# A change to a kernel

A Trainium2 kernel in raw Bass for eight cores. Each change is traced through the code before it is run; then its result is given, and at the end why.

## The inputs

From the reference program:

~~~python
kernel_name = 'mk_decoder_preln_d1_seqx_r8_67efe1'
~~~

The reference program's inputs, by name, type and shape, before any split over the cores:

~~~text
x: float32 [8, 256, 128]
ctx_1024: float32 [8, 256, 128]
mask_SxS2_ff0: float32 [256, 256]
L0_attn_qk_w: float32 [128, 256]
L0_attn_qk_b: float32 [256]
L0_attn_v_w: float32 [128, 128]
L0_attn_cproj_w: float32 [128, 128]
L0_attn_resid_gain: float32 [1, 16, 1, 1]
L0_attn_skip_gain: float32 [1, 16, 1, 1]
L0_attn_centre_gain: float32 [1, 16, 1, 1]
L0_xattn_qkv_base_w: float32 [384, 384]
L0_xattn_qkv_spline_w: float32 [384, 384, 8]
L0_xattn_qkv_scaler: float32 [384, 384]
L0_xattn_out_base_w: float32 [128, 128]
L0_xattn_out_spline_w: float32 [128, 128, 8]
L0_xattn_out_scaler: float32 [128, 128]
L0_ffn_w_gate: int32 [384, 128]
L0_ffn_w_up: int32 [384, 128]
L0_ffn_w_down: int32 [128, 384]
~~~

## The kernel

This version passes the check below. Parts that the changes do not touch are left out, as marked.

~~~python
from contextlib import ExitStack
import numpy as np
import concourse.bass as bass
from concourse import mybir
from concourse.alu_op_type import AluOpType as ALU
ACT = mybir.ActivationFunctionType
F32 = mybir.dt.float32
F32R = mybir.dt.float32r
BF16 = mybir.dt.bfloat16
I32 = mybir.dt.int32
AX = mybir.AxisListType
CORES, S, D, H = 8, 256, 128, 16
P = 128
NT = S // P
HD = D // H
HL = 4
HG = H // HL
FIRST_ADDED = 2
HALVES = 2
ROWS = P // HL
QROWS = 3 * HD
KROWS = QROWS + 2
NB = 8
KP = NB + 1
FT = 3
LEAST = -3.0e38
NEG = -1.0e30
EPS = 1e-5
H_GRID = 0.4
SCALE = 1.0 / float(np.sqrt(HD))
RSQRT_MAGIC = float(0x5F3759DF)
CUBIC = 3.0 / 8.0
RSQRT_SCALE = -0.5 * CUBIC**3
PLANE_ORDER = [k + n for k in range(NB // 2) for n in (0, NB // 2)]
def constants():
# ... lines 36 to 53 left out
    blocks = np.tile(np.repeat(np.eye(HG), P, axis=1), (2, 1))
# ... lines 55 to 70 left out
    def by_tile(a):
        a = np.tile(np.repeat(a, 2, axis=1).T, (H, 1)).reshape(P, NT, 1, P)
        return np.concatenate([a * SCALE, a], axis=2)
# ... lines 74 to 80 left out
COL, COLS, CAUSAL, SEL, ROPE, UNIFORM, BLOCKS = constants()
NCOL = COLS.shape[1]
class Event:
    def __init__(self, sem, per=1, unit=1):
        self.sem, self.per, self.unit = sem, per, unit
    def at(self, t, n=None):
        return (t * self.per + (self.per if n is None else n)) * self.unit
def build(nc, a, out):
    with ExitStack() as ctx:
        def sb(name, shape, dt=F32):
            return ctx.enter_context(nc.sbuf_tensor(name, shape, dt))
        def sem(name):
            return ctx.enter_context(nc.semaphore(name))
        def event(name, per=1, unit=1):
            return Event(sem(name), per, unit)
        def await_(eng, ev, t, n=None):
            eng.wait_ge(ev.sem, ev.at(t, n))
        banks = [ctx.enter_context(nc.psum_tensor(f"bank{n}", [P, 512], F32)) for n in range(8)]
# ... lines 99 to 101 left out
        def col(name):
            c = S + P + COL[name]
            return first[:, c:c + 1]
# ... lines 105 to 134 left out
        def kan_w(n, c):
            return spl[:, n, c] if c < NB else base[:, n]
# ... lines 137 to 158 left out
        def keep_clock(pe, n, bank):
            for _ in range(n):
                nc.tensor.matmul(bank[:], ident_b[:], causal_b[:, 0].unsqueeze(1).broadcast_to([P, HG, P]),
                                 start=True, stop=True, skip_group_check=True)
        def warm_up(pe, n, bank):
            for _ in range(n):
                nc.tensor.matmul(bank[:], idle_in[:, 0:P], idle_in[:], start=True, stop=True, skip_group_check=True)
        def keep_clock_beside(pe, n, bank, first_col):
            for _ in range(n):
                nc.tensor.matmul(bank[:, first_col:512], idle_in[:, 0:P], idle_in[:, first_col:512], start=False, stop=True, skip_group_check=True)
        class Norm:
# ... lines 170 to 179 left out
                def parts(t):
                    v = self.v[t]
                    return [v[:, 0:6], v[:, 6:8], v[:, 6:7], v[:, 7:8]] + [v[:, n:n + 1] for n in range(8, 15)]
# ... lines 183 to 221 left out
            def pe(self, pe, t):
                await_(pe, self.normed, t)
                nc.tensor.transpose(self.bank_of[t][:, 0:P], self.xn[t][:], ident).then_inc(self.turned.sem, 1)
            def act(self, act, t):
                await_(act, self.turned, t)
                nc.scalar.activation(self.xt[:, t], self.bank_of[t][:, 0:P], ACT.Copy, scale=RSQRT_SCALE).then_inc(self.out.sem, 1)
        probs = [sb(f"probs{n}", [P, NT * HG * P]) for n in range(2)]
        o_lane = [sb(f"o_lane{t}", [P, HL, P]) for t in range(NT)]
# ... lines 230 to 233 left out
        class Attention:
# ... lines 235 to 257 left out
            def turned(self, t, half):
                bank, c = self.turn_place[t][half]
                return bank[0:H // HALVES, c:c + P]
            def turn_max(self, t, half):
                heads = slice(half * H // HALVES, (half + 1) * H // HALVES)
                nc.tensor.transpose(self.turned(t, half), self.row_max[t][:, heads], ident).then_inc(self.m_turned.sem, 1)
            def act_split_max(self, act, t, half):
                await_(act, self.m_turned, t, half + 1)
                nc.scalar.activation(self.max_hi[t][half][:], self.turned(t, half), ACT.Copy, scale=self.sign).then_inc(self.m_hi.sem, 1)
            def dve_split_max(self, dve, t, half):
                await_(dve, self.m_hi, t, half + 1)
                nc.vector.scalar_tensor_tensor(out=self.max_lo[t][half][:], in0=self.turned(t, half), scalar=self.sign,
                                               in1=self.max_hi[t][half][:].bitcast(F32), op0=ALU.mult, op1=ALU.subtract).then_inc(self.m_lo.sem, 1)
            def sp_place_max(self, sp, t, half):
                lanes = P // HALVES
                for row, src, made in ((QROWS, self.max_hi[t][half], self.m_hi), (QROWS + 1, self.max_lo[t][half], self.m_lo)):
                    await_(sp, made, t, half + 1)
                    sp.dma_start(self.q_stack[half * lanes + row:(half + 1) * lanes:ROWS, t, :, :].bitcast(F32),
                                 src[:].bitcast(F32)).then_inc(self.m_placed[half].sem, 16)
            def turn_out(self, t):
                for lane in range(HL):
                    last = nc.tensor.transpose(self.out_banks[t][:, lane * P:(lane + 1) * P], self.o_lane[t][:, lane, :], ident)
                last.then_inc(self.o_turned.sem, 1)
            def dve_divide(self, dve, t):
                await_(dve, self.o_turned, t)
                o = self.out_banks[t][:].rearrange("p (l g r) -> p l g r", l=HL, g=HG)
                rsum = self.rsum[t][:].rearrange("p (l g) -> p l g", l=HL)
                nc.vector.reciprocal(rsum, o[:, :, :, HD]).then_inc(self.o_rsum.sem, 1)
                await_(dve, self.o_rsum, t)
                nc.vector.tensor_tensor(self.o_tok[t][:].rearrange("p (g l d) -> p l g d", g=HG, l=HL), o[:, :, :, 0:HD],
                                        rsum.unsqueeze(3).broadcast_to([P, HL, HG, HD]), ALU.mult).then_inc(self.o_norm.sem, 1)
            def pe_flip(self, pe, t):
                await_(pe, self.o_norm, t)
                nc.tensor.transpose(self.flip_banks[t][:, 0:P], self.o_tok[t][:], ident).then_inc(self.flipped.sem, 1)
            def act_flip_out(self, act, t):
                await_(act, self.flipped, t)
                nc.scalar.activation(self.o_feat[:, t], self.flip_banks[t][:, 0:P], ACT.Copy).then_inc(self.flipped_out.sem, 1)
        class SelfAttention(Attention):
            UNITS = [(0, 0, 0), (0, 1, 0), (1, 0, 1), (1, 0, 0), (1, 1, 1), (1, 1, 0)]
# ... lines 297 to 306 left out
            def max_blocks(self, t, part):
                ng = HG // (t + 1)
                return part * ng, ng
            def pe_max(self, pe, u):
                t, pair, part = self.maxed[u]
                g0, ng = self.max_blocks(t, part)
                n_keys = (t + 1) * P
                o = [bank[:].rearrange("p (g k) -> p g k", g=ng) for bank in self.max_banks[u % 2]]
                if u == 0 or self.maxed[u - 1][0] != t:
                    await_(pe, self.q_ready, t)
                    await_(pe, self.k_ready, t)
                if u >= 2:
                    pe.wait_ge(self.s_max.sem, 2 * (u - 1))
                elif u == 1:
                    await_(pe, self.q_ready, 1)
                for l in range(2):
                    nc.tensor.matmul(o[l][:, :, n_keys - P:n_keys], ident_b[:], causal_b[:, 0].unsqueeze(1).broadcast_to([P, ng, P]),
                                     start=True, stop=False, skip_group_check=True)
                for g in range(ng):
                    for l in range(2):
                        r = (2 * pair + l) * ROWS
                        last = nc.tensor.matmul(o[l][:, g, :].rearrange("p (t k) -> p t k", k=P), self.q_stack[r:r + QROWS, t, g0 + g, :],
                                                self.k_stack[r:r + QROWS, 0:t + 1, g0 + g, :], start=False, stop=(g == ng - 1), skip_group_check=True)
                        if g == ng - 1:
                            last.then_inc(self.s_ready.sem, 1)
            def dve_max(self, dve, u, l):
                t, pair, part = self.maxed[u]
                g0, ng = self.max_blocks(t, part)
                h = (2 * pair + l) * HG + g0
                dve.wait_ge(self.s_ready.sem, 2 * u + l + 1)
                o = self.max_banks[u % 2][l][:].rearrange("p (g k) -> p g k", g=ng)
                nc.vector.tensor_reduce(self.row_max[t][:, h:h + ng], o, AX.X, ALU.max, negate=True).then_inc(self.s_max.sem, 1)
            def pe_turn_max(self, pe, t, half):
                if t or half:
                    pe.wait_ge(self.m_lo.sem, t * HALVES + half)
                pe.wait_ge(self.s_max.sem, 2 * (2 if half else 1) if t == 0 else 2 * (6 if half else 4))
                self.turn_max(t, half)
            def bank_of(self, u, l):
                t, pair, kt = self.UNITS[u]
                return self.score_banks[t][0 if t == 0 or kt else 1][l]
            def probs_of(self, t, lane, kt):
                return self.probs[lane % 2][:, kt * HG * P:(kt + 1) * HG * P]
            def pe_masks(self, pe, u):
                t, pair, kt = self.UNITS[u]
                if t == 0 and pair:
                    await_(pe, self.e_done, 0)
                elif t and pair:
                    await_(pe, self.e_done, u - 2)
                elif t:
                    pe.wait_ge(self.s_max.sem, 10 if kt else 12)
                if kt == t:
                    for l in range(2):
                        nc.tensor.matmul(self.bank_of(u, l)[:].rearrange("p (g q) -> p g q", g=HG), ident_b[:],
                                         causal_b[:, 1].unsqueeze(1).broadcast_to([P, HG, P]), start=True, stop=False, skip_group_check=True)
            def pe_scores(self, pe, u):
                t, pair, kt = self.UNITS[u]
                await_(pe, self.m_placed[pair], t)
                for g in range(HG):
                    for l in range(2):
                        r = (2 * pair + l) * ROWS
                        o = self.bank_of(u, l)[:].rearrange("p (g q) -> p g q", g=HG)
                        last = nc.tensor.matmul(o[:, g, :], self.k_stack[r:r + KROWS, kt, g, :], self.q_stack[r:r + KROWS, t, g, :],
                                                start=(g == 0 and kt != t), stop=True, skip_group_check=True)
                        if g == HG - 1:
                            last.then_inc(self.e_ready.sem, 1)
            def act_exp(self, act, u):
                t, pair, kt = self.UNITS[u]
                done = {1: 1, 3: 3, 4: 5}.get(u, 0)
                for l in range(2):
                    await_(act, self.e_ready, u, l + 1)
                    if done or u == 5:
                        act.wait_ge(self.pv.sem, (done if u != 5 else 5) + l)
                    nc.scalar.activation(self.probs_of(t, 2 * pair + l, kt), self.bank_of(u, l)[:], ACT.Exp).then_inc(self.e_done.sem, 1)
            def pe_values(self, pe, t, pair):
                if pair == 0:
                    await_(pe, self.v_ready, t)
                await_(pe, self.e_done, (0 if t == 0 else 3) + pair * (t + 1))
                for l in range(2):
                    lane = 2 * pair + l
                    for kt in range(t + 1):
                        for g in range(HG):
                            last = nc.tensor.matmul(self.values_bank[g * ROWS:(g + 1) * ROWS, lane * P:(lane + 1) * P],
                                                    self.v_aug[:, kt, g * HL + lane, :],
                                                    self.probs_of(t, lane, kt).rearrange("p (g q) -> p g q", g=HG)[:, g, :],
                                                    start=(kt == 0), stop=(kt == t), tile_position=(0, g * ROWS), skip_group_check=True)
                    last.then_inc(self.pv.sem, 1)
            def act_values(self, act, t):
                act.wait_ge(self.pv.sem, HL * (t + 1))
                nc.scalar.activation(self.o_lane[t][:].rearrange("p l q -> p (l q)"), self.values_bank[:], ACT.Copy).then_inc(self.pv_out.sem, 1)
            def pe_turn_out(self, pe, t):
                await_(pe, self.pv_out, t)
                self.turn_out(t)
        class CrossAttention(Attention):
# ... lines 400 to 410 left out
            PARTS = 2
            def max_parts(self, lane):
                ng = HG // self.PARTS
                return [(lane * self.PARTS + n, n * ng, ng) for n in range(self.PARTS)]
            def pe_max(self, pe, t, lane, part=None, fill=0, bank=None):
                r = lane * ROWS
                for n, g0, ng in self.max_parts(lane) if part is None else [self.max_parts(lane)[part]]:
                    o = banks[n % 2][:].rearrange("p (g k) -> p g k", g=ng)
                    if lane == 0:
                        await_(pe, self.q_ready, n)
                        await_(pe, self.k_ready, n)
                    if n >= 2:
                        pe.wait_ge(self.s_max[t].sem, n - 1)
                    elif t:
                        pe.wait_ge(self.s_max[t - 1].sem, HL * self.PARTS - 1 + n)
                    for g in range(ng):
                        last = nc.tensor.matmul(o[:, g, :].rearrange("p (t k) -> p t k", k=P), self.q_stack[r:r + QROWS, t, g0 + g, :],
                                                self.k_stack[r:r + QROWS, 0:NT, g0 + g, :],
                                                start=(g == 0), stop=(g == ng - 1), skip_group_check=True)
                    last.then_inc(self.s_ready[t].sem, 1)
                    keep_clock(pe, fill, bank)
# ... lines 432 to 440 left out
            def pe_turn_max(self, pe, t, half):
                if half:
                    await_(pe, self.m_lo, t, half)
                pe.wait_ge(self.s_max[t].sem, HL * self.PARTS // HALVES * (half + 1))
                self.turn_max(t, half)
            def bank_of(self, lane, kt):
                return self.score_banks[(lane % 2) * NT + kt]
            def probs_of(self, lane, kt):
                return self.probs[lane % 2][:, kt * HG * P:(kt + 1) * HG * P]
            def pe_masks(self, pe, t, lane, key_tiles=range(NT), fill=0):
                free = t * HL + lane - 1
                if free >= 1:
                    pe.wait_ge(self.e_done.sem, free)
                warm_up(pe, fill, self.bank_of(lane, key_tiles[0]))
                for kt in key_tiles:
                    if self.added_by_dve(t, lane, kt):
                        continue
                    o = self.bank_of(lane, kt)[:].rearrange("p (g q) -> p g q", g=HG)
                    for half in range(2):
                        nc.tensor.matmul(o, ident_r[:], mask_k[:, half, kt, t * P:(t + 1) * P].unsqueeze(1).broadcast_to([P, HG, P]),
                                         start=(half == 0), stop=False, skip_group_check=True)
            def added_by_dve(self, t, lane, kt):
                return kt == NT - 1 and t * HL + lane >= FIRST_ADDED
            def pe_scores(self, pe, t, lane):
                await_(pe, self.m_placed[lane // (HL // HALVES)], t)
                for kt in reversed(range(NT)):
                    for g in range(HG):
                        for l in (lane, lane + 1):
                            r = l * ROWS
                            o = self.bank_of(l, kt)[:].rearrange("p (g q) -> p g q", g=HG)
                            added = self.added_by_dve(t, l, kt)
                            last = nc.tensor.matmul(o[:, g, :], self.k_stack[r:r + KROWS, kt, g, :], self.q_stack[r:r + KROWS, t, g, :],
                                                    start=(g == 0 and added), stop=True, skip_group_check=True)
                            if g == HG - 1 and added:
                                last.then_inc(self.unmasked.sem, 1)
                            if g == HG - 1 and kt == 0:
                                last.then_inc(self.e_ready.sem, 1)
            def dve_mask(self, dve, t, lane):
                n, kt = t * HL + lane - FIRST_ADDED, NT - 1
                await_(dve, self.unmasked, n)
                o = self.bank_of(lane, kt)[:].rearrange("p (g q) -> p g q", g=HG)
                nc.vector.tensor_tensor(o, o, mask_t[:, kt, t * P:(t + 1) * P].unsqueeze(1).broadcast_to([P, HG, P]), ALU.add).then_inc(self.mask_added.sem, 1)
            def act_exp(self, act, t, lane):
                n = t * HL + lane
                await_(act, self.e_ready, t, lane + 1)
                if n >= 2:
                    act.wait_ge(self.pv.sem, n - 1)
                for kt in range(NT):
                    if self.added_by_dve(t, lane, kt):
                        await_(act, self.mask_added, n - FIRST_ADDED)
                    last = nc.scalar.activation(self.probs_of(lane, kt), self.bank_of(lane, kt)[:], ACT.Exp)
                last.then_inc(self.e_done.sem, 1)
            def pe_values(self, pe, t, lane):
                n = t * HL + lane
                if lane == 0:
                    await_(pe, self.v_ready, NT - 1)
                await_(pe, self.e_done, t, lane + 1)
                if n:
                    pe.wait_ge(self.pv_out.sem, n)
                for kt in range(NT):
                    for g in range(HG):
                        last = nc.tensor.matmul(banks[6][g * ROWS:(g + 1) * ROWS, 0:P], self.v_aug[:, kt, g * HL + lane, :],
                                                self.probs_of(lane, kt).rearrange("p (g q) -> p g q", g=HG)[:, g, :],
                                                start=(kt == 0), stop=(kt == NT - 1), tile_position=(0, g * ROWS),
                                                skip_group_check=True)
                last.then_inc(self.pv.sem, 1)
            def act_values(self, act, t, lane):
                await_(act, self.pv, t, lane + 1)
                nc.scalar.activation(self.o_lane[t][:, lane, :], banks[6][:, 0:P], ACT.Copy).then_inc(self.pv_out.sem, 1)
            def pe_turn_out(self, pe, t):
                await_(pe, self.pv_out, t)
                self.turn_out(t)
        class Splines:
            def __init__(self, name, source, ready, groups, squares, shared=False, temps=None, planes=None):
                self.source, self.ready_in = source, ready
                self.groups, self.per = groups, 4 // groups
# ... lines 517 to 529 left out
            def at(self, i):
                return slice(i * self.per, (i + 1) * self.per)
            def act_tanh(self, act, t):
                act.wait_ge(*self.ready_in(t))
                nc.scalar.activation(self.planes[t][:, NB], self.source(t), ACT.Tanh, scale=0.5).then_inc(self.tanh_out.sem, 1)
            def act_fold(self, act, t, i):
                act.wait_ge(*self.ready_in(t))
                for k in range(4)[self.at(i)]:
                    last = nc.scalar.activation(self.u[t][:, k], self.source(t), ACT.Abs, bias=col(f"fold{k}"), scale=1.0 / H_GRID)
                last.then_inc(self.folded.sem, 1)
            def act_distance(self, act, t, i):
                u = self.u[t][:, self.at(i)]
                await_(act, self.folded, t, i + 1)
                nc.scalar.activation(u, u, ACT.Abs, bias=col("minus2")).then_inc(self.distance.sem, 1)
            def act_clip(self, act, t, i):
                u = self.u[t][:, self.at(i)]
                await_(act, self.distance, t, i + 1)
                for buf, reach in ((self.far, "plus2"), (self.near, "plus1")):
                    nc.scalar.activation(buf[t][:, self.at(i)], u, ACT.Relu, bias=col(reach), scale=-1.0).then_inc(self.clipped.sem, 1)
            def act_square(self, act, t, i):
                for n, buf in enumerate((self.far, self.near)):
                    await_(act, self.clipped, t, 2 * i + n + 1)
                    nc.scalar.activation(self.squares(t, i)[n], buf[t][:, self.at(i)], ACT.Square).then_inc(self.squared.sem, 1)
            def dve_silu(self, dve, t):
                await_(dve, self.tanh_out, t)
                nc.vector.scalar_tensor_tensor(out=self.planes[t][:, NB], in0=self.planes[t][:, NB], scalar=1.0, in1=self.source(t),
                                               op0=ALU.add, op1=ALU.mult).then_inc(self.silu.sem, 1)
            def dve_cubes(self, dve, t, i):
                far, near = self.far[t][:, self.at(i)], self.near[t][:, self.at(i)]
                far2, near2 = self.squares(t, i)
                await_(dve, self.squared, t, 2 * i + (2 if self.shared else 1))
                nc.vector.scalar_tensor_tensor(out=far, in0=far2, scalar=1.0 / 6.0, in1=far, op0=ALU.mult, op1=ALU.mult).then_inc(self.cubed.sem, 1)
                await_(dve, self.squared, t, 2 * i + 2)
                nc.vector.scalar_tensor_tensor(out=near2, in0=near2, scalar=4.0 / 6.0, in1=near, op0=ALU.mult, op1=ALU.mult).then_inc(self.cubed.sem, 1)
# ... lines 564 to 573 left out
            def pe_wait(self, pe, t, n):
                if n < NB:
                    await_(pe, self.masked, t, n + 1)
                else:
                    await_(pe, self.silu, t)
        norm1 = Norm("norm1", [banks[6], banks[7]])
        norm2 = Norm("norm2", [banks[0], banks[1]])
        norm3 = Norm("norm3", [banks[7], banks[5]])
        self_att = SelfAttention("self", [banks[0:2], banks[2:4]], [[banks[6:8]], [banks[0:2], banks[2:4]]], banks[5],
                                 [[(banks[4], (t * HALVES + half) * P) for half in range(HALVES)] for t in range(NT)],
                                 [banks[5], banks[1]], [banks[5], banks[1]])
        cross = CrossAttention("cross", banks[2:6], [[(banks[6 + t], half * P) for half in range(HALVES)] for t in range(NT)],
                               [banks[7], banks[2]], [banks[7], banks[3]])
        def in_banks(far2, near2):
            return lambda t, i: (far2[:].rearrange("p (k q) -> p k q", k=4), near2[:].rearrange("p (k q) -> p k q", k=4))
        def beside(bank):
            halves = [bank_[:].rearrange("p (n k q) -> p n k q", n=2, k=2) for bank_ in bank]
            return lambda t, i: (halves[i][:, 0], halves[i][:, 1])
        def in_planes(planes):
            return lambda t, i: (planes[t][:, 2 * i:2 * i + 2], planes[t][:, 4 + 2 * i:6 + 2 * i])
# ... lines 594 to 613 left out
        qk = sb("qk", [P, NT, 2 * P])
# ... lines 615 to 621 left out
        cos_done = event("cos_done")
        roped = event("roped")
        hi_done = event("hi_done")
        lo_done = event("lo_done")
        stacked = event("stacked", 2)
        kan_bank = [banks[4], banks[5]]
        kan_v = [banks[4][:, 2 * P:3 * P], banks[2][:, 0:P]]
        kan_v_done = event("kan_v_done")
        def shares_bank(t):
            return t == 0
        rot_bank = [banks[3], banks[3]]
        cross_stack_bank = [[banks[6], banks[7]], [banks[0], banks[1]]]
        def half_blocks(half):
            return slice(half * HG // 2, (half + 1) * HG // 2)
        def by_block(bank):
            return bank[:].rearrange("p (g t q) -> p t g q", g=HG // 2, t=NT)
        out_done = event("out_done")
        x3_added = event("x3_added")
# ... lines 640 to 650 left out
        with nc.Block() as block:
# ... lines 652 to 659 left out
                def load_splines(r, c):
                    sp.dma_start(spl[:, r, c * 4:c * 4 + 4].rearrange("p c o -> p (c o)"), a["spline"][:, r, c]).then_inc(ld_spl[r][c], 16)
# ... lines 662 to 683 left out
            def _(pool):
                for att in (self_att, cross):
                    nc.gpsimd.memset(att.v_aug[:], 0.0).then_inc(ones_set, 1)
                pool.wait_ge(ones_set, 2)
                for att in (self_att, cross):
                    nc.gpsimd.memset(att.v_aug[:, :, :, HD:HD + 1], 1.0).then_inc(ones_set, 1)
                pool.wait_ge(ld["first"], 16)
                pool.wait_ge(ld["bias"], 16)
# ... lines 692 to 699 left out
                def scale(r, c, dst, done):
                    pool.wait_ge(ld_spl[r][c // 4], 16)
                    nc.gpsimd.tensor_tensor(dst, spl[:, r, c], scaler[:, r], ALU.mult).then_inc(done, 1)
# ... lines 703 to 732 left out
            def _(act):
                def bias_high():
                    act.wait_ge(ld["first"], 16)
                    act.wait_ge(ld["bias"], 16)
                    nc.scalar.activation(bias_hl[:], bias, ACT.Copy, scale=col("bias_round")[0:2 * HG]).then_inc(bias_rounded, 1)
                    nc.scalar.activation(blocks_r[:], blocks, ACT.Copy).then_inc(blocks_cast, 1)
                def round_stack(s, t):
                    await_(act, projected, t, s + 1)
                    nc.scalar.activation(hi_scaled[s][t].rearrange("p g q -> p (g q)"), stack_bank[s][t][:], ACT.Copy,
                                         scale=col(("q_round", "k_round")[s])).then_inc(rounded.sem, 1)
                def values_out(t):
                    act.wait_ge(ones_set, 4)
                    await_(act, v_done, t)
                    nc.scalar.activation(self_att.v_aug[:, t, :, 0:HD], v_bank[t][:, 0:D].rearrange("p (h d) -> p h d", d=HD),
                                         ACT.Copy).then_inc(self_att.v_ready.sem, 1)
                def extra_to_sbuf():
                    await_(act, extra, 0)
                    nc.scalar.activation(extra_t[:].rearrange("p t q -> p (t q)"), extra_bank[:, 0:NT * P], ACT.Copy).then_inc(extra_out.sem, 1)
                def qk_to_sbuf(t):
                    await_(act, kan_done, t)
                    if shares_bank(t):
                        await_(act, kan_v_done, t)
                    nc.scalar.activation(qk[:, t], kan_bank[t][:, 0:2 * P], ACT.Copy).then_inc(kan_out.sem, 1)
                def v_to_sbuf(t):
                    await_(act, kan_v_done, t)
                    nc.scalar.activation(cross.v_aug[:, t, :, 0:HD], kan_v[t].rearrange("p (h d) -> p h d", d=HD), ACT.Copy).then_inc(cross.v_ready.sem, 1)
                def high(t):
                    await_(act, roped, t)
                    nc.scalar.activation(qk_hi[:, t], qk[:, t], ACT.Copy).then_inc(hi_done.sem, 1)
                def q_stack_out(half):
                    await_(act, stacked, half, 2)
                    nc.scalar.activation(cross.q_stack[:, :, half_blocks(half), :], by_block(cross_stack_bank[0][half]), ACT.Copy).then_inc(cross.q_ready.sem, 1)
                def load_splines(r, c):
                    act.dma_start(spl[:, r, c * 4:c * 4 + 4].rearrange("p c o -> p (c o)"), a["spline"][:, r, c]).then_inc(ld_spl[r][c], 16)
                def bring_silu():
                    nc.scalar.activation(silu_table[:], col("minus2"), ACT.Silu)
                def gate(t):
                    await_(act, gate_done, t)
                    nc.scalar.activation(h[t].rearrange("p f q -> p (f q)"), gate_bank[t][:, 0:FT * P], ACT.Silu).then_inc(silu_done.sem, 1)
# ... lines 772 to 794 left out
                self_att.act_exp(act, 1)
                await_(act, self_att.e_done, 1)
                ctx_kan.act_square(act, 0, 0)
                self_att.act_values(act, 0)
# ... lines 799 to 801 left out
                self_att.act_exp(act, 2)
                self_att.act_flip_out(act, 0)
                self_att.act_exp(act, 3)
                ctx_kan.act_clip(act, 1, 0)
                self_att.act_exp(act, 4)
                self_att.act_exp(act, 5)
                norm2.act(act, 0)
                act.wait_ge(ctx_kan.masked.sem, NB)
                ctx_kan.act_square(act, 1, 0)
                self_att.act_values(act, 1)
                ctx_kan.act_tanh(act, 1)
                x_kan.act_fold(act, 0, 0)
                self_att.act_flip_out(act, 1)
                x_kan.act_fold(act, 0, 1)
                for i in range(2):
                    x_kan.act_distance(act, 0, i)
# ... lines 818 to 828 left out
                for i in range(2):
                    x_kan.act_clip(act, 1, i)
                for i in range(2):
                    act.wait_ge(x_kan.masked.sem, 4 * (i + 1))
                    x_kan.act_square(act, 1, i)
                x_kan.act_tanh(act, 1)
                qk_to_sbuf(0)
                v_to_sbuf(0)
                high(0)
                qk_to_sbuf(1)
                high(1)
                v_to_sbuf(1)
                for half in range(2):
                    q_stack_out(half)
                for half in range(HALVES):
                    cross.act_split_max(act, 0, half)
                cross.act_exp(act, 0, 0)
                cross.act_exp(act, 0, 1)
                cross.act_values(act, 0, 0)
                cross.act_split_max(act, 1, 0)
                cross.act_exp(act, 0, 2)
                cross.act_values(act, 0, 1)
# ... lines 851 to 885 left out
            def _(pe):
                def bias_stack(s, t):
                    pe.wait_ge(bias_split, 1)
                    pe.wait_ge(blocks_cast, 1)
                    nc.tensor.matmul(stack_bank[s][t][:], bias_hl[:, s * P:(s + 1) * P], blocks_r[:],
                                     start=True, stop=False, skip_group_check=True)
# ... lines 892 to 899 left out
                def values(t):
                    pe.wait_ge(small_w, 1)
                    nc.tensor.matmul(v_bank[t][:, 0:2 * D], norm1.xt[:, t], wv2[:].rearrange("p n d -> p (n d)"), start=True, stop=True).then_inc(v_done.sem, 1)
                def extras():
                    pe.wait_ge(ld["uniform"], 16)
# ... lines 905 to 913 left out
                def project_out(t):
                    await_(pe, self_att.flipped_out, t)
                    nc.tensor.matmul(proj_bank[t][:, 0:D], extra_t[:, t], w_proj, start=True, stop=False)
                    nc.tensor.matmul(proj_bank[t][:, 0:D], self_att.o_feat[:, t], w_proj, start=False, stop=True).then_inc(self_proj.sem, 1)
                def kan(source, w, t, steps, qk=True, v=True):
                    o = kan_bank[t]
                    for i in steps:
                        c = source.order[i]
                        source.pe_wait(pe, t, i)
                        pe.wait_ge(kan_w_ready[w], i + 1)
                        begin = source is ctx_kan and i == 0
                        end = source is x_kan and i == NB
                        if qk:
                            for n in range(2):
                                last = nc.tensor.matmul(o[:, n * P:(n + 1) * P], kan_w(w, c)[:, n * D:(n + 1) * D], source.planes[t][:, c],
                                                        start=(begin and n == 0), stop=False, skip_group_check=True)
                            if end:
                                last.then_inc(kan_done.sem, 1)
                        if v:
                            last = nc.tensor.matmul(kan_v[t], source.planes[t][:, c], kan_w(w, c)[:, 2 * D:3 * D],
                                                    start=(begin and not shares_bank(t)), stop=False, skip_group_check=True)
                            if end:
                                last.then_inc(kan_v_done.sem, 1)
                def ctx_products(t, steps, **parts):
                    if t == 0 and steps[0] == 0:
                        await_(pe, self_att.m_lo, NT - 1)
                    elif t and steps[0] == 0:
                        await_(pe, self_att.pv_out, NT - 1)
                    kan(ctx_kan, 1, t, steps, **parts)
                def x_products(t, steps, **parts):
                    kan(x_kan, 0, t, steps, **parts)
                def rotate(t):
                    pe.wait_ge(ld["rope"], 16)
                    await_(pe, kan_out, t)
                    if t:
                        await_(pe, sin_done, t - 1)
                    nc.tensor.matmul(rot_bank[t][:, 0:2 * P], rope_rot, qk[:, t], start=True, stop=True).then_inc(rotated.sem, 1)
                def stack(half):
                    pe.wait_ge(sel_ready, 1 + HG)
                    await_(pe, hi_done, NT - 1)
                    await_(pe, lo_done, NT - 1)
                    for s in (1, 0):
                        for n, g in enumerate(range(HG)[half_blocks(half)]):
                            o = cross_stack_bank[s][half][:, n * S:(n + 1) * S].rearrange("p (t q) -> p t q", t=NT)
                            nc.tensor.matmul(o, sel_r[:, 2 * s, g, :], qk_hi[:, :, s * P:(s + 1) * P], start=True, stop=False)
                            last = nc.tensor.matmul(o, sel_r[:, 2 * s + 1, g, :], qk_lo[:, :, s * P:(s + 1) * P], start=False, stop=True)
                        last.then_inc(stacked.sem, 1)
                def output(t, steps):
                    pe.wait_ge(out_w_ready, NB + 1)
                    for i in steps:
# ... lines 964 to 977 left out
                def down(t):
                    await_(pe, h_done, t)
                    for f in range(FT):
                        last = nc.tensor.matmul(down_bank[t][:, 0:D], h[t][:, f, :], ffn_w[:, 2, f * P:(f + 1) * P],
                                                start=(f == 0), stop=(f == FT - 1))
                    last.then_inc(down_done.sem, 1)
                pe.wait_ge(idle_set, 1)
                warm_up(pe, 14, banks[0])
                for t in range(NT):
                    for s in range(2):
                        bias_stack(s, t)
                pe.wait_ge(ld["first"], 16)
                for t in range(NT):
                    norm1.pe(pe, t)
                warm_up(pe, 2, banks[0])
                for t in range(NT):
                    project(t)
                pe.wait_ge(cast, 1)
# ... lines 996 to 1015 left out
                self_att.pe_masks(pe, 2)
                self_att.pe_values(pe, 0, 1)
                self_att.pe_scores(pe, 2)
                self_att.pe_masks(pe, 3)
                self_att.pe_scores(pe, 3)
                self_att.pe_turn_out(pe, 0)
                self_att.pe_flip(pe, 0)
                project_out(0)
                self_att.pe_masks(pe, 4)
                self_att.pe_scores(pe, 4)
                self_att.pe_masks(pe, 5)
                self_att.pe_scores(pe, 5)
                ctx_products(0, range(0, 1))
                await_(pe, x2_added, 0)
                self_att.pe_values(pe, 1, 0)
                self_att.pe_values(pe, 1, 1)
                ctx_products(0, range(1, 2))
                await_(pe, self_att.e_done, 5)
                norm2.pe(pe, 0)
                self_att.pe_turn_out(pe, 1)
                ctx_products(0, range(2, 4))
                self_att.pe_flip(pe, 1)
                project_out(1)
                ctx_products(0, range(4, 7))
                await_(pe, x2_added, 1)
                norm2.pe(pe, 1)
                ctx_products(0, range(7, 9))
                ctx_products(1, range(0, 9))
                x_products(0, range(0, 9))
                x_products(1, range(0, 4), v=False)
                rotate(0)
                x_products(1, range(4, 9), v=False)
                rotate(1)
                x_products(1, range(0, 9), qk=False)
                keep_clock(pe, 2, banks[0])
                for half in range(2):
                    stack(half)
                pe.wait_ge(ld["mask_q"], 16)
                pe.wait_ge(mask_ready, 2)
                await_(pe, cos_done, NT - 1)
                cross.pe_max(pe, 0, 0, 0)
                cross.pe_masks(pe, 0, 1, [0])
                cross.pe_max(pe, 0, 0, 1)
                cross.pe_masks(pe, 0, 1, [1])
                for part in range(2):
                    cross.pe_max(pe, 0, 1, part)
                    cross.pe_masks(pe, 0, 0, [part])
                await_(pe, cross.v_ready, NT - 1)
                cross.pe_max(pe, 0, 2, 0, fill=2, bank=banks[7])
                cross.pe_turn_max(pe, 0, 0)
                cross.pe_max(pe, 0, 2, 1, fill=2, bank=banks[7])
                cross.pe_max(pe, 0, 3, fill=2, bank=banks[7])
                cross.pe_max(pe, 1, 0, 0, fill=2, bank=banks[7])
                cross.pe_turn_max(pe, 0, 1)
                cross.pe_max(pe, 1, 0, 1, fill=2, bank=banks[7])
                cross.pe_max(pe, 1, 1, 0)
                keep_clock(pe, 1, banks[7])
                cross.pe_scores(pe, 0, 0)
                cross.pe_max(pe, 1, 1, 1)
                keep_clock(pe, 1, banks[7])
                await_(pe, cross.m_lo, 0)
                cross.pe_max(pe, 1, 2, 0)
                keep_clock(pe, 1, banks[7])
                cross.pe_values(pe, 0, 0)
                cross.pe_masks(pe, 0, 2, fill=2)
                cross.pe_turn_max(pe, 1, 0)
                cross.pe_max(pe, 1, 2, 1)
                cross.pe_values(pe, 0, 1)
                cross.pe_masks(pe, 0, 3, fill=2)
# ... lines 1085 to 1092 left out
                cross.pe_scores(pe, 1, 0)
                await_(pe, cross.m_lo, 1)
                cross.pe_turn_out(pe, 0)
                cross.pe_values(pe, 1, 0)
# ... lines 1097 to 1129 left out
            def _(dve):
                def value_weights():
                    dve.wait_ge(ld["attn"], 16)
                    for n, dst in ((0, wv2[:, 0]), (1, wv2[:, 1]), (2, wv_skip[:])):
                        last = nc.vector.tensor_tensor(dst.rearrange("p (h d) -> p h d", d=HD), vw.rearrange("p (h d) -> p h d", d=HD),
                                                       gains[:, n, :].unsqueeze(2).broadcast_to([P, H, HD]), ALU.mult)
                    last.then_inc(small_w, 1)
# ... lines 1137 to 1144 left out
                def centre(t):
                    await_(dve, self_att.v_ready, t)
                    nc.vector.tensor_copy(v_centre[:, t], v_bank[t][:, D:2 * D]).then_inc(centre_out.sem, 1)
                def residual(t, done, bank, added):
                    await_(dve, done, t)
                    nc.vector.tensor_tensor(x[:, t], x[:, t], bank[:, 0:D], ALU.add).then_inc(added.sem, 1)
                    await_(dve, added, t)
                def rope(t):
                    dve.wait_ge(ld["rope"], 16)
                    await_(dve, kan_out, t)
                    if shares_bank(t):
                        await_(dve, cross.v_ready, t)
                    nc.vector.tensor_tensor(qk_cos[:, t], kan_bank[t][:, 0:2 * P], cos[:, t], ALU.mult).then_inc(cos_done.sem, 1)
                    await_(dve, rotated, t)
                    nc.vector.tensor_tensor(qk[:, t], rot_bank[t][:, 0:2 * P], sin[:, t], ALU.mult).then_inc(sin_done.sem, 1)
                    await_(dve, cos_done, t)
                    await_(dve, sin_done, t)
                    nc.vector.tensor_tensor(qk[:, t], qk[:, t], qk_cos[:, t], ALU.add).then_inc(roped.sem, 1)
                def low(t):
                    await_(dve, hi_done, t)
                    nc.vector.tensor_tensor(qk_lo[:, t], qk[:, t], qk_hi[:, t].bitcast(F32), ALU.subtract).then_inc(lo_done.sem, 1)
                def k_stack_out(half):
                    await_(dve, stacked, half, 1)
                    nc.vector.tensor_scalar(cross.k_stack[:, :, half_blocks(half), :], by_block(cross_stack_bank[1][half]), col("max_rows"), None,
                                            ALU.add).then_inc(cross.k_ready.sem, 1)
                def gated(t):
                    await_(dve, silu_done, t)
                    await_(dve, up_done, t)
                    nc.vector.tensor_tensor(h[t].rearrange("p f q -> p (f q)"), h[t].rearrange("p f q -> p (f q)"), up_bank[t][:, 0:FT * P],
                                            ALU.mult).then_inc(h_done.sem, 1)
# ... lines 1175 to 1265 left out
def laid_out(inputs, core):
    i = {n: np.asarray(v) for n, v in inputs.items()}
    def heads(w):
        return w.reshape(H, 3, HD, *w.shape[1:]).swapaxes(0, 1).reshape(w.shape)
    def stacked(w, parts_of_ones):
        w = w.reshape(*w.shape[:-1], 2, HG, HL, 1, HD)
        o = np.zeros((*w.shape[:-2], ROWS), w.dtype)
        o[..., 0:QROWS] = np.repeat(w, 3, axis=-2).reshape(*w.shape[:-2], QROWS)
        if parts_of_ones:
            o[..., 1, :, :, QROWS:KROWS] = 1
        return o.reshape(*w.shape[:-5], 2 * HG * P)
    def tiles(m):
        return m.reshape(NT, P, -1).transpose(1, 0, 2).reshape(P, -1)
    def pieces(w):
        w = np.moveaxis(w, 0, -1)
        return np.moveaxis(w.reshape(-1, P, *w.shape[1:]), 0, 1)
    x = i["x"][core]
    gains = [np.tile(i[f"L0_attn_{n}_gain"].reshape(1, H), (P, 1)) for n in ("resid", "centre", "skip")]
# ... lines 1284 to 1288 left out
    arrays = {
        "first": np.concatenate([tiles(x), np.eye(P, dtype=np.float32), COLS], axis=1),
        "bias": np.concatenate([np.tile(stacked(i["L0_attn_qk_b"], True).reshape(2, HG, P).swapaxes(0, 1).reshape(HG, 2 * P), (2, 1)), BLOCKS], axis=1),
# ... lines 1292 to 1302 left out
def kernel(**inputs):
# ... lines 1304 to 1307 left out
    aps = {n: nc.dram_tensor(f"in_{n}", v.shape, mybir.dt.from_np(v.dtype), kind="ExternalInput").ap() for n, v in arrays[0].items()}
    out = nc.dram_tensor("out_tokens", (NT, P, D), F32, kind="ExternalOutput").ap()
# ... lines 1310 to 1313 left out
~~~

## The check

Each version is built for the chip and then run in the instruction-level simulator with its race detector on. The run must end, and the outputs must be finite and agree with the reference within bounds. A version can fail by a data race, a semaphore race, a deadlock, NaN or inf, wrong values, a read of memory that it has not written, or a refusal by the build. The simulator fills memory that was never written with NaN and refuses most reads of bytes that still belong to an earlier tile.

## Change 1, to the kernel above

~~~diff
--- before.py
+++ after.py
@@ -493,7 +493,7 @@
             def pe_values(self, pe, t, lane):
                 n = t * HL + lane
                 if lane == 0:
-                    await_(pe, self.v_ready, NT - 1)
+                    await_(pe, self.v_ready, 0)
                 await_(pe, self.e_done, t, lane + 1)
                 if n:
                     pe.wait_ge(self.pv_out.sem, n)
@@ -582,7 +582,7 @@
         self_att = SelfAttention("self", [banks[0:2], banks[2:4]], [[banks[6:8]], [banks[0:2], banks[2:4]]], banks[5],
                                  [[(banks[4], (t * HALVES + half) * P) for half in range(HALVES)] for t in range(NT)],
                                  [banks[5], banks[1]], [banks[5], banks[1]])
-        cross = CrossAttention("cross", banks[2:6], [[(banks[6 + t], half * P) for half in range(HALVES)] for t in range(NT)],
+        cross = CrossAttention("cross", banks[2:6], [[(banks[7], (t * HALVES + half) * P) for half in range(HALVES)] for t in range(NT)],
                                [banks[7], banks[2]], [banks[7], banks[3]])
         def in_banks(far2, near2):
             return lambda t, i: (far2[:].rearrange("p (k q) -> p k q", k=4), near2[:].rearrange("p (k q) -> p k q", k=4))
@@ -625,12 +625,10 @@
         lo_done = event("lo_done")
         stacked = event("stacked", 2)
         kan_bank = [banks[4], banks[5]]
-        kan_v = [banks[4][:, 2 * P:3 * P], banks[2][:, 0:P]]
+        kan_v = [banks[6][:, t * P:(t + 1) * P] for t in range(NT)]
         kan_v_done = event("kan_v_done")
-        def shares_bank(t):
-            return t == 0
         rot_bank = [banks[3], banks[3]]
-        cross_stack_bank = [[banks[6], banks[7]], [banks[0], banks[1]]]
+        cross_stack_bank = [[banks[2], banks[3]], [banks[0], banks[1]]]
         def half_blocks(half):
             return slice(half * HG // 2, (half + 1) * HG // 2)
         def by_block(bank):
@@ -750,12 +748,12 @@
                     nc.scalar.activation(extra_t[:].rearrange("p t q -> p (t q)"), extra_bank[:, 0:NT * P], ACT.Copy).then_inc(extra_out.sem, 1)
                 def qk_to_sbuf(t):
                     await_(act, kan_done, t)
-                    if shares_bank(t):
-                        await_(act, kan_v_done, t)
                     nc.scalar.activation(qk[:, t], kan_bank[t][:, 0:2 * P], ACT.Copy).then_inc(kan_out.sem, 1)
-                def v_to_sbuf(t):
-                    await_(act, kan_v_done, t)
-                    nc.scalar.activation(cross.v_aug[:, t, :, 0:HD], kan_v[t].rearrange("p (h d) -> p h d", d=HD), ACT.Copy).then_inc(cross.v_ready.sem, 1)
+                def v_to_sbuf():
+                    await_(act, kan_v_done, NT - 1)
+                    for t in range(NT):
+                        last = nc.scalar.activation(cross.v_aug[:, t, :, 0:HD], kan_v[t].rearrange("p (h d) -> p h d", d=HD), ACT.Copy)
+                    last.then_inc(cross.v_ready.sem, 1)
                 def high(t):
                     await_(act, roped, t)
                     nc.scalar.activation(qk_hi[:, t], qk[:, t], ACT.Copy).then_inc(hi_done.sem, 1)
@@ -805,9 +803,9 @@
                 ctx_kan.act_clip(act, 1, 0)
                 self_att.act_exp(act, 4)
                 self_att.act_exp(act, 5)
-                norm2.act(act, 0)
                 act.wait_ge(ctx_kan.masked.sem, NB)
                 ctx_kan.act_square(act, 1, 0)
+                norm2.act(act, 0)
                 self_att.act_values(act, 1)
                 ctx_kan.act_tanh(act, 1)
                 x_kan.act_fold(act, 0, 0)
@@ -832,16 +830,14 @@
                     act.wait_ge(x_kan.masked.sem, 4 * (i + 1))
                     x_kan.act_square(act, 1, i)
                 x_kan.act_tanh(act, 1)
-                qk_to_sbuf(0)
-                v_to_sbuf(0)
-                high(0)
-                qk_to_sbuf(1)
-                high(1)
-                v_to_sbuf(1)
+                for t in range(NT):
+                    qk_to_sbuf(t)
+                    high(t)
                 for half in range(2):
                     q_stack_out(half)
-                for half in range(HALVES):
-                    cross.act_split_max(act, 0, half)
+                cross.act_split_max(act, 0, 0)
+                v_to_sbuf()
+                cross.act_split_max(act, 0, 1)
                 cross.act_exp(act, 0, 0)
                 cross.act_exp(act, 0, 1)
                 cross.act_values(act, 0, 0)
@@ -931,14 +927,12 @@
                                 last.then_inc(kan_done.sem, 1)
                         if v:
                             last = nc.tensor.matmul(kan_v[t], source.planes[t][:, c], kan_w(w, c)[:, 2 * D:3 * D],
-                                                    start=(begin and not shares_bank(t)), stop=False, skip_group_check=True)
+                                                    start=begin, stop=False, skip_group_check=True)
                             if end:
                                 last.then_inc(kan_v_done.sem, 1)
                 def ctx_products(t, steps, **parts):
-                    if t == 0 and steps[0] == 0:
-                        await_(pe, self_att.m_lo, NT - 1)
-                    elif t and steps[0] == 0:
-                        await_(pe, self_att.pv_out, NT - 1)
+                    if parts.get("qk", True) and steps[0] == 0:
+                        await_(pe, *((self_att.m_lo, NT - 1), (self_att.pv_out, NT - 1))[t])
                     kan(ctx_kan, 1, t, steps, **parts)
                 def x_products(t, steps, **parts):
                     kan(x_kan, 0, t, steps, **parts)
@@ -986,6 +980,7 @@
                 for t in range(NT):
                     for s in range(2):
                         bias_stack(s, t)
+                warm_up(pe, 2, banks[0])
                 pe.wait_ge(ld["first"], 16)
                 for t in range(NT):
                     norm1.pe(pe, t)
@@ -1019,35 +1014,43 @@
                 self_att.pe_masks(pe, 3)
                 self_att.pe_scores(pe, 3)
                 self_att.pe_turn_out(pe, 0)
+                await_(pe, self_att.m_lo, NT - 1)
+                warm_up(pe, 4, banks[4])
                 self_att.pe_flip(pe, 0)
+                warm_up(pe, 3, banks[4])
                 project_out(0)
                 self_att.pe_masks(pe, 4)
                 self_att.pe_scores(pe, 4)
                 self_att.pe_masks(pe, 5)
                 self_att.pe_scores(pe, 5)
-                ctx_products(0, range(0, 1))
+                warm_up(pe, 4, banks[4])
+                ctx_products(0, range(0, 1), v=False)
                 await_(pe, x2_added, 0)
                 self_att.pe_values(pe, 1, 0)
+                await_(pe, self_att.e_done, 4)
+                norm2.pe(pe, 0)
                 self_att.pe_values(pe, 1, 1)
-                ctx_products(0, range(1, 2))
+                ctx_products(0, range(1, 2), v=False)
                 await_(pe, self_att.e_done, 5)
-                norm2.pe(pe, 0)
+                warm_up(pe, 4, banks[2])
                 self_att.pe_turn_out(pe, 1)
-                ctx_products(0, range(2, 4))
+                ctx_products(0, range(2, 4), v=False)
+                warm_up(pe, 2, banks[2])
                 self_att.pe_flip(pe, 1)
+                warm_up(pe, 3, banks[2])
                 project_out(1)
-                ctx_products(0, range(4, 7))
+                ctx_products(0, range(4, 7), v=False)
+                warm_up(pe, 6, banks[2])
                 await_(pe, x2_added, 1)
                 norm2.pe(pe, 1)
-                ctx_products(0, range(7, 9))
-                ctx_products(1, range(0, 9))
-                x_products(0, range(0, 9))
+                ctx_products(0, range(7, 9), v=False)
+                ctx_products(1, range(0, 9), v=False)
+                x_products(0, range(0, 9), v=False)
                 x_products(1, range(0, 4), v=False)
                 rotate(0)
                 x_products(1, range(4, 9), v=False)
                 rotate(1)
-                x_products(1, range(0, 9), qk=False)
-                keep_clock(pe, 2, banks[0])
+                ctx_products(0, range(0, 9), qk=False)
                 for half in range(2):
                     stack(half)
                 pe.wait_ge(ld["mask_q"], 16)
@@ -1057,25 +1060,28 @@
                 cross.pe_masks(pe, 0, 1, [0])
                 cross.pe_max(pe, 0, 0, 1)
                 cross.pe_masks(pe, 0, 1, [1])
+                x_products(0, range(0, 5), qk=False)
                 for part in range(2):
                     cross.pe_max(pe, 0, 1, part)
                     cross.pe_masks(pe, 0, 0, [part])
-                await_(pe, cross.v_ready, NT - 1)
-                cross.pe_max(pe, 0, 2, 0, fill=2, bank=banks[7])
+                x_products(0, range(5, 9), qk=False)
+                cross.pe_max(pe, 0, 2, 0)
                 cross.pe_turn_max(pe, 0, 0)
-                cross.pe_max(pe, 0, 2, 1, fill=2, bank=banks[7])
-                cross.pe_max(pe, 0, 3, fill=2, bank=banks[7])
-                cross.pe_max(pe, 1, 0, 0, fill=2, bank=banks[7])
+                ctx_products(1, range(0, 5), qk=False)
+                cross.pe_max(pe, 0, 2, 1)
+                ctx_products(1, range(5, 9), qk=False)
+                cross.pe_max(pe, 0, 3, 0)
+                x_products(1, range(0, 5), qk=False)
+                cross.pe_max(pe, 0, 3, 1)
+                x_products(1, range(5, 9), qk=False)
+                cross.pe_max(pe, 1, 0, 0)
                 cross.pe_turn_max(pe, 0, 1)
-                cross.pe_max(pe, 1, 0, 1, fill=2, bank=banks[7])
+                cross.pe_max(pe, 1, 0, 1)
                 cross.pe_max(pe, 1, 1, 0)
-                keep_clock(pe, 1, banks[7])
                 cross.pe_scores(pe, 0, 0)
                 cross.pe_max(pe, 1, 1, 1)
-                keep_clock(pe, 1, banks[7])
                 await_(pe, cross.m_lo, 0)
                 cross.pe_max(pe, 1, 2, 0)
-                keep_clock(pe, 1, banks[7])
                 cross.pe_values(pe, 0, 0)
                 cross.pe_masks(pe, 0, 2, fill=2)
                 cross.pe_turn_max(pe, 1, 0)
@@ -1152,8 +1158,6 @@
                 def rope(t):
                     dve.wait_ge(ld["rope"], 16)
                     await_(dve, kan_out, t)
-                    if shares_bank(t):
-                        await_(dve, cross.v_ready, t)
                     nc.vector.tensor_tensor(qk_cos[:, t], kan_bank[t][:, 0:2 * P], cos[:, t], ALU.mult).then_inc(cos_done.sem, 1)
                     await_(dve, rotated, t)
                     nc.vector.tensor_tensor(qk[:, t], rot_bank[t][:, 0:2 * P], sin[:, t], ALU.mult).then_inc(sin_done.sem, 1)
~~~

### Trace

1. Inventory, in diff order.
   - Cross `pe_values`: `v_ready` target goes from 2 to 1.
   - Cross turn places go from banks 6 and 7 to bank 7, columns 0 to 511.
   - `kan_v` moves from banks 4 and 2 to bank 6, columns 0:128 and 128:256. `shares_bank` goes. The q stack banks go from 6, 7 to 2, 3.
   - ACT: `qk_to_sbuf` loses a wait; one `v_to_sbuf()` reads both tiles and increments once; `norm2.act(0)` comes after `act_square(1, 0)`; `v_to_sbuf` sits between the two splits.
   - PE: v starts with `start=begin`; the wait in `ctx_products` is rewritten; warm-ups are added on banks 0, 4 and 2; `norm2.pe(0)` moves up; v products spread among the `pe_max` calls; bank 7 fills are removed.
   - DVE: `rope` loses the `v_ready` wait.

2. `v_ready` count. `last.then_inc(cross.v_ready.sem, 1)` runs once, so the value is 1. `await_(pe, self.v_ready, 0)` asks for 1 if `per` is 1 (the old trips at 0 and NT-1 match that). The printed waits for 2, on PE and in `rope`, are removed. ScalarE is strict FIFO per the Trainium skill's PSUM page, so the increment on the second activation covers the first read.

3. Do the v groups survive in bank 6? Order: context t=0 steps 0..8, x t=0 0..4 and 5..8, context t=1 0..4 and 5..8, x t=1 0..4 and 5..8. The t=0 start clears the bank's bits. The t=1 start clears them again, as the skill's PSUM page describes for a whole bank, but tile 0 has had its last add (x step 8) and data is not erased. Tile 1 then overwrites columns 128:256 and accumulates. No other PE write reaches bank 6 in between: `pe_max` uses 0/1, masks 2..5, turns bank 7.

4. Who used bank 6 before? Self scores of t=0 were read by exp 0 and 1; PE passed `e_done` well beyond those. The spline squares may lie in banks 6/7 (constructor lines left out). The first bank 6 v write follows `rotate(1)`, which waits `kan_out` 1, and x t=1 steps that waited `masked` 8 and `silu`. The masks come after the cubes that read the squares, so any such readers are finished.

5. Who reads bank 6 as PE rewrites it? ACT waits `kan_v_done` 2, raised by the last x step for t=1. `pe_values(0, 0)` starts in bank 6 only after `v_ready` 1, after both reads. That closes the bank collision.

6. q stack in banks 2 and 3. Bank 3 was the rotation bank; DVE reads it for `sin_done`, then `roped`, then `hi_done`, and `stack` waits `hi_done` 2. Bank 2 was last used by warm-ups on the same engine. Then `pe_masks(0, 0, [part])` writes banks 2 and 3 while ACT may copy them out? `pe_max(0,0,0)` waits `q_ready` and `k_ready` 1, `pe_max(0,0,1)` waits 2 of each, and both precede these masks. `pe_masks(0,1,[0])` and `[1]` write banks 4 and 5, guarded by `cos_done` 2, which itself followed `kan_out`.

7. `rope` without the shared-bank wait. DVE reads bank 4 after `kan_out` 1; with v moved, PE does not write bank 4 again until the masks. ACT's read of it was complete at `kan_out`. The removed waits protected only the v columns that used to live there.

8. Turn places in bank 7. `turn_max(0,0)` writes columns 0:128; the fills on bank 7 that would overwrite it are gone from the printed part. `turn_max(0,1)` first waits `m_lo` 1, whose DVE step followed ACT's `m_hi`. `turn_max(1,0)` has no wait of its own, so could it meet tile 0's second half being read? `await_(pe, cross.m_lo, 0)` stands before `pe_max(1, 2, 0)`, ahead of it, and covers both halves. `pe_turn_out(0)` into bank 7 comes after `m_lo` 1, all four. Lines 1085 to 1092 are left out.

9. Circular wait around `v_to_sbuf`? ACT: split(0,0), then `kan_v_done` 2, then split(0,1). PE reaches the second `kan_v_done` before `turn_max(0,1)`. On the way it needs `s_max` of tile 0: `pe_max(0,3,1)` has n=7 and wants 6. DVE can give these with only `m_hi` 1 met. Its second split needs all eight maxima, hence cannot sit earlier. `pe_max(1,0,0)` wants 7. No cycle.

10. Rewritten wait. `*(...)[t]` unpacks the chosen pair. With t=0, qk and step 0 it waits `m_lo` 1; with t=1, `pv_out` 1. For `qk=False` it is skipped; bank 6 is covered by step 4. `kan_done` increments only with qk, still once per tile, and `kan_v_done` only with v.

11. Late reads of `ctx_kan.planes` and the weights. Who might overwrite them? The printed ACT code writes nothing there before the cross exps, and those follow `v_to_sbuf`, hence all v products. Aliases in left-out constructor and pool lines cannot be seen.

12. `norm2.pe(0)` into bank 0 before `pe_values(1,1)`. Unit 4 is (1,1,1), banks 0/1; `e_done` 4 means both lanes were read. Can exp 4 finish? It wants `pv` 5 and 6, given by `pe_values(1,0)`, already issued. `normed` 0 needs only the residual, awaited. Exp 5 wants 5 and 6 as well, so `pe_values(1,1)` gets its `e_done` 5. ACT's later `norm2.act(0)` sits behind `masked` 8, DVE work on context tile 0 whose squares were issued earlier. Nothing writes bank 0 in between.

13. Warm-ups. Bank 0 after `bias_stack`: the existing bank 0 warm-up also falls between `bias_stack` and `project`, so bank 0 holds no bias. Bank 4: all four turned maxima are read at self `m_lo` 2 tiles; the products open with `start=True` afterwards, and later warm-ups leave bank 4 alone. Bank 2: used after `e_done` 5, so unit 5's bank is read. Three more pairs surround `project_out(1)`; `proj_bank` is left out, though the wait on `x2_added` 0 before values in bank 5 and on 1 before bank 1 fits banks 5 and 1.

14. Earlier `await m_lo` before `pe_flip(0)`. The self ACT splits are in left-out lines ahead of `act_exp(2)`, needing `act_values(0)` at most, and `pe_values(0,1)` and `turn_out(0)` are already issued. Only a DVE order with residual 0 before the last split would lock; `dve` is left out.

15. Weighing. No printed line gives a failure. The riskiest new access is cross values writing bank 6 over the v results, closed by `v_ready` after both reads; next is `turn_max(1,0)` in shared bank 7, closed by `await_(pe, cross.m_lo, 0)`. Left-out bank and DVE order keep a small doubt. The forecast is a pass.

Verdict before the run: it passes the check (chance of passing: 84 in 100).

### Result

The version passed the check.

## Why change 1 passed

A near version failed with a data race:

~~~text
PsumBankConflict: PSUM bank conflict (core 0): PE WRITE(bank7) and the earlier Activation READ(bank7) both use PSUM bank 7, partitions 0-31, and nothing orders them: the earlier instruction is Activation instruction #98 and engine PE is only synchronized with Activation instructions through #95.
Prior Instruction I-415 : ACT Activation wait:S[cross_m_turned]>=2 out=[dt.float32r@max_hi0_1_set:[[128, 8], [1, 128]]] in=[dt.float32@bank7_set+128:[[512, 8], [1, 128]], 0, -1, 0] func=ActivationFunctionType.Copy  update:S[cross_m_hi]++1
[cut]
~~~

From that version to this one:

~~~diff
--- before.py
+++ after.py
@@ -1079,11 +1079,8 @@
                 cross.pe_max(pe, 1, 0, 1)
                 cross.pe_max(pe, 1, 1, 0)
-                keep_clock(pe, 2, banks[7])
                 cross.pe_scores(pe, 0, 0)
                 cross.pe_max(pe, 1, 1, 1)
-                keep_clock(pe, 1, banks[7])
                 await_(pe, cross.m_lo, 0)
                 cross.pe_max(pe, 1, 2, 0)
-                keep_clock(pe, 1, banks[7])
                 cross.pe_values(pe, 0, 0)
                 cross.pe_masks(pe, 0, 2, fill=2)
~~~

The tightest place is bank 7. The change puts all four turned maxima of the cross attention there: `(banks[7], (t * HALVES + half) * P)`. After `turn_max(0, 1)`, ACT and then DVE read columns 128:256, and PE must leave the bank alone until those reads end.

This version has no PE write to bank 7 between that turn and `await_(pe, cross.m_lo, 0)`. That wait follows both DVE splits, and each DVE split waited for ACT's `m_hi`. Only afterwards does `turn_max(1, 0)` write the bank.

The near version still had `keep_clock(pe, 2, banks[7])` and `keep_clock(pe, 1, banks[7])` before the wait. The message shows a PE write to bank 7 against ACT #98. That is the `max_hi0_1` read at `bank7_set+128`, waiting for `cross_m_turned` 2, while PE was ordered only through #95. The message does not name the PE instruction; the first of those fills is likely. `pe_scores(0, 0)` waits for `m_placed[0]`, which covers only the first half.

In the earlier kernel the fills in these places, of one matmul each, were safe because tile 0 turned in bank 6.

The rule is in the message and in the Trainium skill's PSUM page: two engines on one bank and quadrant must be ordered, even at different columns.

On a chip. No chip run of this version is shown, and a pass in the simulator leaves that open.

The trace in hindsight. The forecast was right. Step 8 decided it: it noted that the bank 7 fills were gone and closed the shared bank with `await_(pe, cross.m_lo, 0)`.

Step 2 is false: "The printed waits for 2, on PE and in `rope`". The wait in `rope` ran only for t = 0 and asked for 1; only PE's asked for 2.

One clause of step 8 is false: "`turn_max(1,0)` has no wait of its own". `pe_turn_max` always waits for `s_max[t]`, here for 4. What it lacks for half 0 is a wait on `m_lo`, so the step's conclusion stands.

Step 13 is false: "Three more pairs surround `project_out(1)`". After the first bank 2 warm-up there are three single calls, of 2, 3 and 6 matmuls.

Steps 4, 12, 13 and 14 leaned partly on left-out lines: square placement, DVE order, `proj_bank` and the self ACT splits. The pass settles those doubts for the simulator only, along with the plane aliases of step 11.

To carry over. When turned results move into a bank that also takes clock-keeping matmuls, list every PE write to that bank between the turn and the wait that covers its last ACT or DVE read. A wait for the first half does not cover the second.
